# A change to a kernel

A Trainium2 kernel in raw Bass. Each change is traced through the code before it is run; then its result is given, and at the end why.

## The inputs

From the reference program:

~~~python
kernel_name = 'mk_perceiver_d2_seqx_r4_4dc64f'
~~~

The reference program's inputs, by name, type and shape:

~~~text
x: float32 [16, 64, 256]
ctx_1024: float32 [16, 1601, 256]
L0_xattn_Wq: float32 [256, 256]
L0_xattn_bq: float32 [256]
L0_xattn_Wk: float32 [256, 256]
L0_xattn_bk: float32 [256]
L0_xattn_Wv: float32 [256, 256]
L0_xattn_bv: float32 [256]
L0_attn_in_proj_w: float32 [1024, 256]
L0_attn_in_proj_b: float32 [1024]
L0_attn_conv_w: float32 [512, 1, 4]
L0_attn_conv_b: float32 [512]
L0_attn_x_proj_w: float32 [48, 512]
L0_attn_dt_proj_w: float32 [512, 16]
L0_attn_dt_proj_b: float32 [512]
L0_attn_A_log: float32 [512, 16]
L0_attn_D_param: float32 [512]
L0_attn_out_proj_w: float32 [256, 512]
L0_attn_out_proj_b: float32 [256]
L0_ffn_W_fc: float32 [1024, 256]
L0_ffn_W_proj: float32 [256, 1024]
L1_xattn_Wq: float32 [256, 256]
L1_xattn_bq: float32 [256]
L1_xattn_Wk: float32 [256, 256]
L1_xattn_bk: float32 [256]
L1_xattn_Wv: float32 [256, 256]
L1_xattn_bv: float32 [256]
L1_xattn_Wo: float32 [256, 256]
L1_xattn_bo: float32 [256]
L1_attn_Wq: float32 [256, 256]
L1_attn_bq: float32 [256]
L1_attn_Wk: float32 [256, 256]
L1_attn_bk: float32 [256]
L1_attn_Wv: float32 [256, 256]
L1_attn_bv: float32 [256]
L1_attn_Wo: float32 [256, 256]
L1_attn_bo: float32 [256]
L1_attn_Wtq: float32 [2, 256]
L1_attn_btq: float32 [2]
L1_attn_Wfq: float32 [256, 2]
L1_attn_bfq: float32 [256]
L1_ffn_gate_w: float32 [256, 8]
L1_ffn_gate_b: float32 [8]
L1_ffn_w1: float32 [8, 256, 256]
L1_ffn_b1: float32 [8, 256]
L1_ffn_w2: float32 [8, 256, 256]
L1_ffn_b2: float32 [8, 256]
~~~

## The kernel

This version passes the check below. Parts that the changes do not touch are left out, as marked.

~~~python
from contextlib import ExitStack
import numpy as np
import concourse.bass as bass
from concourse import mybir
F32 = mybir.dt.float32
F32R = mybir.dt.float32r
BF16 = mybir.dt.bfloat16
U32 = mybir.dt.uint32
ALU = mybir.AluOpType
ACT = mybir.ActivationFunctionType
AX = mybir.AxisListType
P = 128
B, L, D = 16, 64, 256
LK = 1601
TOK = B * L
TILES = TOK // P
KD = D // P
HALF = 512
EPS = 1e-5
NEG = -3.0e38
ROWS = LK // P
MAIN = ROWS * P
REST = LK - MAIN
SC_W = [min(HALF, LK - c * HALF) for c in range(4)]
DI, DS, DTR, KC = 512, 16, 16, 4
CH = DI // P
FF = 1024
FM = FF // P
H, DH = 16, 16
HG = P // DH
DV = DH + 1
E, TOPK = 8, 2
# ... lines 33 to 44 stand in the diff
def tools(nc, ctx):
    def sb(name, shape, dt=F32):
        return ctx.enter_context(nc.sbuf_tensor(name, shape, dt))
    def ps(name, shape=(P, HALF), dt=F32):
        return ctx.enter_context(nc.psum_tensor(name, list(shape), dt))
    def sem(name):
        return ctx.enter_context(nc.semaphore(name))
    return sb, ps, sem
def col(k, name, i=0):
    a, _ = COLS[name]
    return k.cols[:, a + i:a + i + 1]
def rowvec(k, name):
    return k.rows[:, ROWV[name], :]
def tile_stats(e, k, t):
    pick = (lambda a: a[:, t, :]) if isinstance(t, int) else (lambda a: a[:, bass.ds(t, 1), :].squeeze(1))
    return e.bn_stats(pick(k.stats), pick(k.x))
def load_columns(e, k, i, r):
    e.dma_start(k.cT[r][:, :, :, :], k.ctxT[2 * i:2 * i + 2].rearrange("b (c p) n -> p b c n", p=P)
                ).then_inc(k.s_dT[r], 16)
def load_rows(e, k, i, r):
    e.dma_start(k.cN[r][:, :, :, :], k.ctx[2 * i:2 * i + 2, 0:MAIN, :].rearrange("b (p c) d -> p b c d", c=ROWS)
                ).then_inc(k.s_dN[r], 16)
def load_rest(e, k):
    e.dma_start(k.cR[0:64, :, :], k.ctx[:, MAIN:MAIN + 64, :].rearrange("b p d -> p b d")).then_inc(k.s_dR, 16)
    e.dma_start(k.cR[64:REST, :, :], k.ctx[:, MAIN + 64:LK, :].rearrange("b p d -> p b d")).then_inc(k.s_dR, 16)
NORMED = (range(0, 4), range(4, 7), range(7, 8))
def project_in(e, k, n, dst):
    c, h = n % CH, n // CH % 2
    at = (n // (2 * CH) * CH + c) * P
    for kt in range(KD):
        i = e.matmul(dst, k.w_in[:, kt, at:at + P], k.xT[:, kt, h * HALF:(h + 1) * HALF], start=kt == 0, stop=kt == 1)
    return i
def xb(k, n):
    if n % 4 >= 2:
        return k.xz[:, n % 2, :]
    t = 4 * (n // 4) + 2 * (n % 2)
    return k.xn[:, t:t + 2, :].rearrange("p t d -> p (t d)")
def cross_attention(nc, k, loads):
    scale = 1.0 / float(D) ** 0.5
    with ExitStack() as ctx:
        sb, ps, sem = tools(nc, ctx)
        qT = k.xn[:, :, :].rearrange("p t d -> p (t d)").rearrange("p (c n) -> p c n", c=KD)
# ... lines 87 to 96 left out
        on = sb("on", [P, D])
        onT = sb("onT", [P, KD, P])
        S = ps("S", [P, 4 * HALF])
# ... lines 100 to 137 left out
        bank = [S[:, i * HALF:(i + 1) * HALF] for i in range(4)]
# ... lines 139 to 158 left out
        def _(e):
            e.wait_ge(k.s_const, k.n_ident)
            def turn_first(half):
                for t in range(4 * half, 4 * half + 4):
                    e.wait_ge(s_x0, t + 1)
                    for c in range(KD):
                        i = e.transpose(bank[t // 2][:, (2 * (t % 2) + c) * P:(2 * (t % 2) + c + 1) * P],
                                        prob[half][:, (t % 4) * D + c * P:(t % 4) * D + (c + 1) * P], k.ident[:, :])
                    if t % 2:
                        i.then_inc(s_t0, 1)
            def project(half):
# ... lines 170 to 181 left out
                for t in range(4 * half, 4 * half + 4):
                    for c in range(KD):
                        i = e.matmul(X[:, t:t + 1], qT[:, c, t * P:(t + 1) * P], col(k, "bk0", c),
                                     start=c == 0, stop=c == 1)
                i.then_inc(s_qb, 1)
            def turn(i, g):
                if 4 * i + g >= 2:
                    e.wait_ge(s_te, 4 * i + g - 1)
                for c in groups[g]:
                    j = e.transpose(tps[g % 2][0:n_keys(c), (c % 4) * P:(c % 4 + 1) * P], prob[i % 2][:, keys(c)],
                                    k.ident[:, :])
                j.then_inc(s_tp, 1)
            def scores(i):
# ... lines 195 to 197 left out
                for c, w in enumerate(SC_W):
# ... lines 199 to 215 left out
            def weighted(i):
# ... lines 217 to 219 left out
                for c in range(KD):
                    j = e.transpose(X[:, c * P:(c + 1) * P], on[:, c * P:(c + 1) * P], k.ident[:, :])
# ... lines 222 to 229 left out
            def turn_normed(n):
# ... lines 231 to 236 left out
                for u in range(2):
                    for c in range(KD):
                        j = e.transpose(dst[:, (2 * u + c) * P:(2 * u + c + 1) * P],
                                        k.xn[:, 2 * n + u, c * P:(c + 1) * P], k.ident[:, :])
# ... lines 241 to 282 left out
        def _(e):
            def move(half):
                for n in range(4 * half, 4 * half + 4):
                    part, m, h = pblocks[n]
                    e.wait_ge(s_pp, n + 1)
                    if part == 0:
                        e.activation(qT[:, m, h * HALF:(h + 1) * HALF], tps[n % 2][:, :], ACT.Identity,
                                     bias=col(k, "bq0", m)).then_inc(s_pe, 1)
# ... lines 291 to 343 left out
            e.activation(xb(k, 0), bank[2], ACT.Identity, bias=col(k, "inb", 0)).then_inc(s_xb, 1)
# ... lines 345 to 347 left out
        def _(e):
# ... lines 349 to 369 left out
            e.tensor_tensor(k.x[:, :, :], k.x[:, :, :],
                            rowvec(k, "bv0").unsqueeze(1).to_broadcast([P, TILES, D]), ALU.add)
# ... lines 372 to 429 left out
                    tile_stats(e, k, i - 2).then_inc(s_st, 1)
                if i == TILES:
                    deviations(1)
                if i <= TILES:
                    e.reciprocal(rinv[:, :], total[(i - 1) % 2][:, :]).then_inc(s_ri, 1)
                    e.wait_ge(s_ri, i)
                    e.wait_ge(s_pv, i)
                    if i >= 2:
                        e.wait_ge(s_ot, i - 1)
                    e.tensor_scalar(on[:, :], O[:, 0:D], rinv[:, :], None, ALU.mult).then_inc(s_on, 1)
                if i == TILES - 1:
                    normalise(0)
                if i == TILES:
                    normalise(1)
            deviations(2)
            normalise(2)
UNITS = [(h, cp) for h in range(2) for cp in range(CH // 2)]
STEPS = len(UNITS) * DS
SLOTS = 3
def load_states(e, m, g):
    h = UNITS[2 * g // DS][0]
    n = 2 * g % DS
    rows = m.b_dram[h, n:n + 2, :].rearrange("n t -> (n t)")
    e.dma_start(m.bs[g % SLOTS][:, :, :].rearrange("p n t -> p (n t)"),
                rows.unsqueeze(0).to_broadcast([P, 2 * HALF])).then_inc(m.s_bs[g % SLOTS], 16)
def mamba(nc, k, m, loads):
    with ExitStack() as ctx:
        sb, ps, sem = tools(nc, ctx)
        NB = 3
        Q = 2 * P
        dbu = [sb(f"dbu{i}", [P, 2, HALF]) for i in range(NB)]
        weighed = [sb(f"weighed{i}", [P, 4 * Q]) for i in range(2)]
        acc = [sb(f"yacc{i}", [P, Q]) for i in range(2)]
        ysb = k.xz[:, :, :].rearrange("p i n -> p (i n)")
        CT = sb("CT", [P, TILES, 2 * DS])
        S = [k.xn[:, 4:8, :].rearrange("p t d -> p (t d)")] + [k.w_in[:, i, :] for i in range(2)]
        NS = len(S)
        A = [ps(f"A{i}", [P, 2 * HALF]) for i in range(2)]
        Y = ps("Y", [P, 2 * HALF])
        T = ps("T", [P, 2 * HALF])
        acc4 = [weighed[1][:, r * HALF:(r + 1) * HALF].rearrange("p (b l) -> p b l", l=L) for r in range(2)]
# ... lines 471 to 476 stand in the diff
        s_cv = sem("m_cv")
        s_xe = sem("m_xe")
        s_rz = sem("m_rz")
        s_dl = sem("m_dl")
        s_du = sem("m_du")
        s_dup = sem("m_dup")
        s_dg = sem("m_dg")
        s_z = sem("n_z")
        s_A = sem("n_A")
        s_bu = sem("n_bu")
        s_h = sem("n_h")
        s_t = sem("n_t")
        s_e0 = sem("n_e0")
        s_e1 = sem("n_e1")
        s_q = sem("n_q")
        s_y = sem("n_y")
        s_yf = sem("n_yf")
        s_yc = sem("n_yc")
        s_tt = sem("n_tt")
        s_yg = sem("n_yg")
        s_o = sem("n_o")
        s_xa = sem("n_xa")
        s_vp = sem("n_vp")
        s_vo = sem("n_vo")
        block = ctx.enter_context(nc.Block())
        pe_steps = ([("in", n) for n in range(1, 8)] + [("xj", 0), ("in", 8), ("in", 9), ("dt", 0), ("dt", 1), ("in", 10),
                    ("dt", 2), ("dt", 3), ("in", 11), ("xj", 1), ("in", 12), ("dt", 4), ("dt", 5), ("in", 13), ("dt", 6),
                    ("dt", 7), ("in", 14), ("in", 15), ("CT", 0), ("vo", 0), ("vo", 1)])
        ac_steps = [("xb", 1), ("u", 0), ("xb", 2), ("xb", 3), ("u", 1), ("xb", 4), ("u", 2), ("xb", 5), ("xb", 6), ("u", 3),
                    ("xb", 7), ("u", 4), ("u", 5), ("gate", 0), ("gate", 1), ("u", 6), ("abs", 0), ("abs", 1), ("gate", 2),
                    ("abs", 2), ("abs", 3), ("u", 7), ("gate", 3), ("gate", 4), ("abs", 4), ("abs", 5), ("gate", 5),
                    ("abs", 6), ("abs", 7), ("gate", 6), ("gate", 7), ("exp", 1), ("exp", 0), ("ln", 0), ("ln", 1), ("ln", 2),
                    ("neg", 0), ("CT", 0)]
        pe_at = {step: i + 1 for i, step in enumerate(pe_steps)}
        ac_at = {step: i + 1 for i, step in enumerate(ac_steps)}
        halves = [m.delta[:, :, h * HALF:(h + 1) * HALF] for h in range(2)]
        def out(t, n):
            return A[t // 4][:, (t % 4) * D:(t % 4 + n) * D]
        def landed(s):
            return m.s_bs[(s // 2) % SLOTS], 16 * (s // 2 // SLOTS + 1)
        def half(a, u):
# ... lines 518 to 523 left out
        def c_of(s, q):
            return CT[:, 4 * UNITS[s // DS][0] + q, DS + s % DS:DS + s % DS + 1]
        def turned(s):
            u, n = divmod(s, DS)
            return (u - 1, (n - 4) // 2) if u and n in (4, 6) else None
        @block.sync
        def _(e):
            loads(e)
            e.wait_ge(s_xe, 2)
            e.dma_start(m.b_dram.rearrange("h n t -> n h t"), m.bc[32:32 + DS, :].rearrange("n (h t) -> n h t", h=2)
# ... lines 534 to 541 left out
        def _(e):
            def add_parts(c):
                e.wait_ge(s_fa, ac_at["ln", 2])
# ... lines 545 to 553 left out
            for s in range(STEPS):
# ... lines 555 to 560 left out
                if s % DS == 0:
                    u = s // DS
# ... lines 563 to 571 left out
                e.tensor_tensor(dbu[s % NB][:, :, :], half(m.du, s // DS), row, ALU.mult).then_inc(s_bu, 1)
        @block.scalar
        def _(e):
            by_batch = lambda a: a.rearrange("p (b l) -> p b l", l=L)[:, :, 1:L]
            def gate_part(n):
                c, h = n % CH, n // CH
                e.wait_ge(s_fp, pe_at["in", 8 + n])
                e.activation(m.sres[:, c, h * HALF:(h + 1) * HALF], zp[n % 4], ACT.Silu,
                             bias=col(k, "inb", CH + c)).then_inc(s_fa, 1)
            def keep_block(n):
                e.wait_ge(s_fp, pe_at["in", n])
                if n >= 6:
                    e.wait_ge(s_cv, 4 * (n - 4) + 4)
                e.activation(xb(k, n), zp[n % 4], ACT.Identity, bias=col(k, "inb", n % CH)).then_inc(s_fa, 1)
            def silu_u(n):
                c, h = n % CH, n // CH
                e.wait_ge(s_cv, 4 * n + 4)
                e.activation(m.u[:, c, h * HALF:(h + 1) * HALF].rearrange("p (b l) -> p b l", l=L),
                             acc4[n % 2][:, :, :], ACT.Silu).then_inc(s_fa, 1)
            def absolute(n):
                e.wait_ge(s_fp, pe_at["dt", n])
                e.activation(halves[n // CH][:, n % CH, :], dq[n % 2], ACT.Abs, bias=col(k, "dtb", n % CH)
                             ).then_inc(s_fa, 1)
# ... lines 595 to 625 left out
            e.wait_ge(s_rz, 2 * CH)
            e.wait_ge(s_fa, ac_at["abs", 7])
            a0, aw = COLS["alog"]
            e.activation(expA[:, :], k.cols[:, a0:a0 + aw], ACT.Exp).then_inc(s_fa, 1)
            e.activation(m.delta[:, :, :], m.delta[:, :, :], ACT.Exp, scale=-1.0).then_inc(s_fa, 1)
            e.wait_ge(s_fa, ac_at["exp", 0])
            for part in (halves[0][:, 0:2, :], halves[0][:, 2:4, :], halves[1]):
                e.activation(part, part, ACT.Ln, bias=1.0).then_inc(s_fa, 1)
            e.mul(m.negA[:, :, :].rearrange("p c n -> p (c n)"), expA[:, :], -1.0).then_inc(s_fa, 1)
            e.wait_ge(s_fa, ac_at["neg", 0])
            def decays(s):
                (h, cp), n = UNITS[s // DS], s % DS
                if s in (0, DS):
                    e.wait_ge(s_dl, 2 * (s // DS + 1))
                if s in (2 * DS, 3 * DS):
                    e.wait_ge(s_dup, 4 * (s // DS - 1))
                if s >= 2:
                    e.wait_ge(s_h, s - 1)
                for j in range(2):
                    c = 2 * cp + j
                    i = e.activation(by_batch(A[s % 2][:, j * HALF:(j + 1) * HALF]),
                                     by_batch(m.delta[:, c, h * HALF:(h + 1) * HALF]), ACT.Exp,
                                     scale=m.negA[:, c, n:n + 1])
                i.then_inc(s_A, 1)
            def weigh(s, b):
                e.wait_ge(s_t, 2 * s + b + 1)
                if s >= 2:
                    e.wait_ge(s_y, 2 * (s - 2) + b + 1)
                for q in (2 * b, 2 * b + 1):
                    if q < 3 or not on_dve(s):
                        i = e.activation(weighed[s % 2][:, q * Q:(q + 1) * Q], T[:, q * Q:(q + 1) * Q], ACT.Copy,
                                         scale=c_of(s, q))
                i.then_inc((s_e0, s_e1)[b], 1)
            def keep_sum(u, b):
                e.wait_ge(s_y, 2 * ((u + 1) * DS - 1) + b + 1)
                if b:
                    e.wait_ge(s_yf, u + 1)
                if u:
                    e.wait_ge(s_tt, 2 * u)
                w = slice(0, 2 * Q) if b == 0 else slice(2 * Q, 3 * Q)
                e.activation(ysb[:, w], Y[:, w], ACT.Copy).then_inc(s_yc, 1)
            e.wait_ge(s_z, 2)
# ... lines 668 to 673 stand in the diff
            for s in range(STEPS):
                if s + 2 < STEPS:
                    decays(s + 2)
                weigh(s, 1)
                u = s // DS - 1
                first = u >= 0 and s % DS == 0
                if first:
                    keep_sum(u, 0)
                weigh(s, 0)
                if first:
                    keep_sum(u, 1)
            for b in range(2):
                keep_sum(len(UNITS) - 1, b)
            e.wait_ge(s_vp, 3)
            e.activation(k.sd2[:, 0:2], k.veps2[:, 0:2], ACT.Sqrt)
        @block.vector
        def _(e):
            def convolve(n):
                c, r = n % CH, n % 2
                x = xb(k, n).rearrange("p (b l) -> p b l", l=L)
                if n:
                    e.wait_ge(s_fa, ac_at["xb", n])
                if n >= 2:
                    e.wait_ge(s_fa, ac_at["u", n - 2])
                for j in range(KC):
                    tap = col(k, "convw", c * KC + KC - 1 - j)
                    if j == 0:
                        e.tensor_scalar(acc4[r][:, :, :], x, tap, col(k, "convb", c), ALU.mult, ALU.add).then_inc(s_cv, 1)
                    else:
                        e.wait_ge(s_cv, 4 * n + j)
                        e.scalar_tensor_tensor(acc4[r][:, :, j:L], x[:, :, 0:L - j], tap, acc4[r][:, :, j:L],
                                               ALU.mult, ALU.add).then_inc(s_cv, 1)
            def keep_rows(h):
                hs = slice(h * HALF, (h + 1) * HALF)
                e.wait_ge(s_fp, pe_at["xj", h])
                e.tensor_copy(dtr[:, hs], xq[h][0:DTR, :])
                e.tensor_copy(m.bc[32:64, hs], xq[h][32:64, :]).then_inc(s_xe, 1)
            def positive(n):
                e.wait_ge(s_fp, pe_at["dt", n])
                e.wait_ge(s_fa, ac_at["abs", n])
                e.tensor_scalar(m.du[:, n % CH, n // CH * HALF:(n // CH + 1) * HALF], dq[n % 2],
                                col(k, "dtb", n % CH), 0.0, ALU.add, ALU.max).then_inc(s_rz, 1)
            def add_parts(c):
                e.wait_ge(s_fa, ac_at["ln", c // 2])
                hs = slice(0, HALF)
                e.tensor_tensor(m.delta[:, c, hs], m.delta[:, c, hs], m.du[:, c, hs], ALU.add).then_inc(s_dl, 1)
            for n in range(6):
                convolve(n)
            keep_rows(0)
            convolve(6)
            positive(0)
            positive(1)
            convolve(7)
            positive(2)
            positive(3)
            keep_rows(1)
            for c in range(CH):
                i = e.tensor_scalar(m.diagD[:, c, :], k.ident[:, :], col(k, "dpar", c), None, ALU.mult)
            i.then_inc(s_dg, 1)
            for n in range(CH, 2 * CH):
                positive(n)
            e.wait_ge(k.s_rows, 16)
            e.tensor_tensor(k.x[:, :, :], k.x[:, :, :],
                            rowvec(k, "outb").unsqueeze(1).to_broadcast([P, TILES, D]), ALU.add)
            e.wait_ge(s_fa, ac_at["abs", 7])
            e.wait_ge(s_rz, 2 * CH)
            e.wait_ge(s_xe, 2)
# ... lines 741 to 749 stand in the diff
                e.wait_ge(s_dl, c + 1)
                e.tensor_tensor(m.du[:, c, 0:HALF], m.delta[:, c, 0:HALF], m.u[:, c, 0:HALF], ALU.mult).then_inc(s_du, 1)
            for c in range(2, CH):
                add_parts(c)
            e.wait_ge(s_z, 2)
            def scan(s):
                e.wait_ge(s_A, s + 1)
                e.wait_ge(s_bu, s + 1)
                if s >= NS:
                    e.wait_ge(s_t, 2 * (s - NS) + 2)
                e.tensor_tensor_scan(S[s % NS], A[s % 2][:, :], dbu[s % NB][:, :, :].rearrange("p c n -> p (c n)"),
                                     0.0, ALU.mult, ALU.add).then_inc(s_h, 1)
            def weigh(s):
                u, n = divmod(s, DS)
                e.wait_ge(s_fa, ac_at["CT", 0])
                e.wait_ge(s_t, 2 * s + 2)
                e.wait_ge(s_e1, s + 1)
                src = T[:, 3 * Q:4 * Q]
                if n == 0:
                    i = e.tensor_scalar(acc[u % 2][:, :], src, c_of(s, 3), None, ALU.mult)
                else:
                    e.wait_ge(s_q, dve_before(s))
                    i = e.scalar_tensor_tensor(acc[u % 2][:, :], src, c_of(s, 3), acc[u % 2][:, :], ALU.mult, ALU.add)
                i.then_inc(s_q, 1)
            def close(u):
                last = (u + 1) * DS
                e.wait_ge(s_q, dve_before(last))
                e.wait_ge(s_y, 2 * last)
                if u:
                    e.wait_ge(s_tt, 2 * u)
                e.tensor_tensor(ysb[:, 3 * Q:4 * Q], acc[u % 2][:, :], Y[:, 3 * Q:4 * Q], ALU.add).then_inc(s_yf, 1)
            def gate(u, j):
                e.wait_ge(s_tt, 2 * u + j + 1)
                b = j if u == len(UNITS) - 1 else 0
                g = half(m.sres, u)[:, j, :]
                h, cp = UNITS[u]
                dst = k.gated[:, 2 * cp + j, :] if h else g
                e.tensor_tensor(dst, T[:, b * HALF:(b + 1) * HALF], g, ALU.mult).then_inc(s_yg, 1)
            scan(0)
            for s in range(STEPS):
                if s + 1 < STEPS:
# ... lines 791 to 793 left out
                if s and s % DS == 0:
                    close(s // DS - 1)
# ... lines 796 to 817 left out
        def _(e):
# ... lines 819 to 827 left out
            def turn(s, b):
                if b == 0:
# ... lines 830 to 834 left out
                    if s == 0:
                        e.wait_ge(s_fa, ac_at["CT", 0])
                        e.wait_ge(s_vo, 2)
# ... lines 838 to 840 left out
                for q in (2 * b, 2 * b + 1):
                    for j in range(2):
                        i = e.transpose(T[:, q * Q + j * P:q * Q + (j + 1) * P],
                                        S[s % NS][:, j * HALF + q * P:j * HALF + (q + 1) * P], k.ident[:, :])
                i.then_inc(s_t, 1)
            def add(s, b):
                u = s // DS
                if s % DS == 0 and u:
# ... lines 849 to 851 left out
                e.matmul(Y[:, w], k.ident[:, :], weighed[s % 2][:, w], start=False, stop=True, skip_group_check=True
                         ).then_inc(s_y, 1)
            def turn_sum(u, j):
# ... lines 855 to 857 left out
                for q in range(4):
                    i = e.transpose(T[:, b * HALF + q * P:b * HALF + (q + 1) * P], ysb[:, q * Q + j * P:q * Q + (j + 1) * P],
                                    k.ident[:, :])
                i.then_inc(s_tt, 1)
            def out_proj(t):
                for c in range(CH):
# ... lines 864 to 868 left out
            def project(n):
                if n >= 5:
                    e.wait_ge(s_fa, ac_at[("xb", n - 4) if n < 12 else ("gate", n - 12)])
                project_in(e, k, n, zp[n % 4]).then_inc(s_fp, 1)
            def x_proj(h):
                e.wait_ge(s_fa, ac_at["u", CH * h + CH - 1])
                for c in range(CH):
                    i = e.matmul(xq[h][0:64, :], k.w_xp[:, c, :], m.u[:, c, h * HALF:(h + 1) * HALF],
                                 start=c == 0, stop=c == CH - 1)
                i.then_inc(s_fp, 1)
            def dt_proj(n):
                h, c = n // CH, n % CH
                e.wait_ge(s_xe, h + 1)
                if n >= 2:
                    e.wait_ge(s_fa, ac_at["abs", n - 2])
                    e.wait_ge(s_rz, n - 1)
                e.matmul(dq[n % 2], k.w_dt[:, c * P:(c + 1) * P], dtr[:, h * HALF:(h + 1) * HALF],
                         start=True, stop=True).then_inc(s_fp, 1)
            for n in range(1, 8):
                project(n)
            x_proj(0)
            project(8)
            project(9)
            dt_proj(0)
            dt_proj(1)
            project(10)
            dt_proj(2)
            dt_proj(3)
            project(11)
            x_proj(1)
            project(12)
            dt_proj(4)
            dt_proj(5)
            project(13)
            dt_proj(6)
            dt_proj(7)
            project(14)
            project(15)
            e.wait_ge(s_fa, ac_at["gate", 2 * CH - 1])
            e.wait_ge(s_xe, 2)
            e.wait_ge(s_dg, 1)
            for t in range(TILES):
# ... lines 911 to 926 stand in the diff
                    turn(s, b)
                if s:
                    for b in range(2):
                        add(s - 1, b)
                if turned(s):
                    e.wait_ge(s_e0, s + 1)
                    turn_sum(*turned(s))
            e.wait_ge(s_yg, 2 * (len(UNITS) - 2))
            out_proj(0)
            for b in range(2):
                add(STEPS - 1, b)
            out_proj(1)
            e.wait_ge(s_e1, STEPS)
            e.wait_ge(s_q, dve_before(STEPS))
            for j in range(2):
                turn_sum(len(UNITS) - 1, j)
            for t in range(2, TILES // 2):
                out_proj(t)
QUARTERS = 4
QT = 2 * P
OPS = 14
SPAN = 32
HC = H * SPAN // P
LEAD = 3
def ffn_and_heads(nc, k):
    beta, thr, spikes = 0.9, 1.0, 5
    scale = float(DH) ** -0.5
    with ExitStack() as ctx:
        sb, ps, sem = tools(nc, ctx)
        r_sb = [sb(f"r{i}", [P, 2, QT]) for i in range(2)]
        hT = [sb(f"fhT{i}", [P, FM, QT]) for i in range(2)]
        y = [sb(f"y{i}", [P, 2 * D]) for i in range(2)]
        mem = [sb(f"mem{i}", [P, 2 * D]) for i in range(2)]
        drive, cnt = (k.xz[:, i, :] for i in range(2))
        bvT = sb("bvT", [P, KD, P])
        cvec = sb("cvec", [P, D])
        mv3 = sb("mv3", [P, TILES, 2])
        veps3 = sb("veps3", [P, TILES])
        sd3 = sb("sd3", [P, TILES])
        rstd3 = sb("rstd3", [P, TILES])
        s_d = sem("f_d")
        s_fp = sem("f_pe")
        s_fa = sem("f_act")
# ... lines 970 to 984 left out
        on = sb("hon", [P, D])
# ... lines 986 to 990 left out
        S = [ps(f"hS{i}", [P, 2 * HALF]) for i in range(2)]
        T = [ps(f"hT{i}") for i in range(2)]
# ... lines 993 to 1040 left out
        pe_steps = [("out", 2), ("t2", 0), ("t2", 1), *fc(0), ("t2", 2), ("out", 3), ("cb", 0), ("pr", 0), ("kp", 0), ("vp", 0),
                    ("cb", 1), *fc(1), ("t2", 3), ("pr", 1), *fc(2), ("t3", 0), ("pr", 2), *fc(3), ("t3", 1), ("pr", 3),
                    ("kp", 1), ("vp", 1), ("t3", 2), ("kp", 2), ("vp", 2), ("kp", 3), ("vp", 3), ("t3", 3),
                    ("qp",), ("row",), ("qk", 0), ("sum",), ("qk", 1), ("sumsq",), ("qk", 2), ("qk", 3)]
        ac_steps = [("r2", 1), ("x2", 0), ("x2", 1), ("r2", 2), *sq(0), ("x2", 2), ("cv", 0), ("r2", 3), ("y", 0), ("v", 0),
                    *sq(1), ("x2", 3), ("r3", 0), ("y", 1), *sq(2), ("x3", 0), ("r3", 1), ("y", 2), *sq(3), ("x3", 1),
                    ("r3", 2), ("y", 3), ("v", 1), ("x3", 2), ("v", 2), ("v", 3), ("r3", 3), ("x3", 3),
                    ("nrm",), ("qk", 0), ("qk", 1), ("std",), ("qk", 2), ("qk", 3)]
# ... lines 1049 to 1054 left out
        pe_at, ac_at, ve_at = ({step: i + 1 for i, step in enumerate(steps)} for steps in (pe_steps, ac_steps, ve_steps))
# ... lines 1056 to 1061 left out
        def _(e):
            for p in range(QUARTERS):
                e.wait_ge(s_fa, ac_at["v", p])
# ... lines 1065 to 1070 left out
        def _(e):
# ... lines 1072 to 1074 left out
            done = lambda ins, *name: mark(ins, pe_at, "pe", s_fp, *name)
            ac = lambda *name: e.wait_ge(s_fa, ac_at[name])
            ve = lambda *name: e.wait_ge(s_fv, ve_at[name])
            def out_proj(g):
                bank = normed[g]
                for u in range(2):
                    t = 2 * g + u - HT
                    for c in range(CH):
                        j = e.matmul(bank[:, u * D:(u + 1) * D], k.gated[:, c, t * P:(t + 1) * P], k.w_out[:, c, :],
                                     start=c == 0, stop=c == CH - 1)
                done(j, "out", g)
            def turn_normed2(q):
                ve("xn2", q)
                for u in range(2):
                    for c in range(KD):
                        j = e.transpose(normed[q][:, (2 * u + c) * P:(2 * u + c + 1) * P],
                                        k.xn[:, 2 * q + u, c * P:(c + 1) * P], k.ident[:, :])
                done(j, "t2", q)
            def turn_value_bias():
                ac("x2", 1)
                for c in range(KD):
                    j = e.transpose(X[:, c * P:(c + 1) * P], rowvec(k, "bv4")[:, c * P:(c + 1) * P], k.ident[:, :])
                done(j, "cb", 0)
            def project_value_bias():
                ac("cv", 0)
                for c in range(KD):
                    j = e.matmul(X[:, D:2 * D], bvT[:, c, :], k.w4[3][:, c, :], start=c == 0, stop=c == 1)
# ... lines 1102 to 1135 left out
            def turn_normed3(q):
# ... lines 1137 to 1140 left out
                for t in (2 * q, 2 * q + 1):
                    for c in range(KD):
                        j = e.transpose(T[0][:, (2 * (t % 2) + c) * P:(2 * (t % 2) + c + 1) * P],
                                        k.xn[:, t, c * P:(c + 1) * P], k.ident[:, :])
# ... lines 1145 to 1156 left out
            def turn_rotated(t, part):
# ... lines 1158 to 1167 left out
                for c in range(HC):
                    at = part * H + c * P // SPAN
                    j = e.transpose(T[1][:, c * P:(c + 1) * P],
                                    rot[t % 2][:, at:at + P // SPAN, :].rearrange("p h d -> p (h d)"), k.ident[:, :])
# ... lines 1172 to 1196 left out
            def turn(t, g):
# ... lines 1198 to 1202 left out
                for u in range(4):
                    h = 2 * (4 * g + u)
                    j = e.transpose(T[0][:, u * P:(u + 1) * P], sm[t % 2][:, h:h + 2, :].rearrange("p h n -> p (h n)"),
                                    k.ident[:, :])
# ... lines 1207 to 1220 left out
            def turn_out(t):
# ... lines 1222 to 1227 left out
                for g in range(KD):
                    j = e.transpose(T[1][:, g * P:(g + 1) * P], on[:, g * P:(g + 1) * P], k.ident[:, :])
# ... lines 1230 to 1238 left out
            def turn_normed(n):
# ... lines 1240 to 1244 left out
                for t in (2 * n, 2 * n + 1):
                    for c in range(KD):
                        j = e.transpose(T[1][:, (2 * (t % 2) + c) * P:(2 * (t % 2) + c + 1) * P],
                                        k.xn[:, t, c * P:(c + 1) * P], k.ident[:, :])
# ... lines 1249 to 1272 left out
            def phases():
# ... lines 1274 to 1276 left out
                for t in range(HT):
                    for c in range(KD):
                        j = e.matmul(SUMS[:, 2 * t:2 * t + 2], k.xT[:, c, t * P:(t + 1) * P], k.w5v[:, c, D:D + 2],
                                     start=c == 0, stop=c == 1)
                done(j, "qp")
            def project_phase(n):
# ... lines 1283 to 1285 left out
                elif n >= 2:
                    ac("qk", n - 2)
                for c in range(KD):
                    j = e.matmul(QK[m], k.w5[w][:, c, m * P:(m + 1) * P], k.xT[:, c, 0:HALF], start=c == 0, stop=c == 1)
                done(j, "qk", n)
# ... lines 1291 to 1354 left out
        def _(e):
            done = lambda ins, *name: mark(ins, ac_at, "ac", s_fa, *name)
            pe = lambda *name: e.wait_ge(s_fp, pe_at[name])
# ... lines 1358 to 1366 left out
            def squares(q):
                for n in range(FM // 2):
                    p = q * (FM // 2) + n
                    pe("fc", p)
                    if p >= 2:
                        e.wait_ge(s_fa, ac_at["sq", p - 2])
# ... lines 1373 to 1375 left out
                    e.wait_ge(s_fa, ac_at["re", p])
# ... lines 1377 to 1444 left out
            def move_phase(n):
                w, m = n // 2, n % 2
                pe("qk", n)
                done(e.activation((k.w_in[:, m, 0:HALF], k.kT[:, m, :])[w], QK[m], ACT.Identity,
                                  bias=col(k, ("bq5", "bk5")[w], m)), "qk", n)
# ... lines 1450 to 1456 left out
            done(e.activation(bvT[:, :, :], X[:, 0:D].rearrange("p (c n) -> p c n", c=KD), ACT.Copy), "cv", 0)
# ... lines 1458 to 1499 left out
        def _(e):
# ... lines 1501 to 1505 left out
            e.wait_ge(s_fp, pe_at["out", 3])
# ... lines 1507 to 1540 left out
        def _(e):
            bias = rowvec(k, "bq4").rearrange("p (h d) -> p h d", d=DH)
            e.wait_ge(k.s_w4, k.n_w4)
            pe = lambda *name: e.wait_ge(s_fp, pe_at[name])
            ac = lambda *name: e.wait_ge(s_fa, ac_at[name])
# ... lines 1546 to 1622 left out
            def keys(p):
                pe("kp", p)
                done(e.tensor_tensor(k.qkb[:, 2 * p:2 * p + 2, H:2 * H, :], O[:, :].rearrange("p (u h d) -> p u h d", u=2, d=DH),
                                     rowvec(k, "bk4").rearrange("p (h d) -> p h d", d=DH).unsqueeze(1).to_broadcast(
# ... lines 1627 to 1758 left out
            done(e.tensor_tensor(cvec[:, :], X[:, D:2 * D], rowvec(k, "bo4"), ALU.add), "cvec", 0)
# ... lines 1760 to 1804 left out
def phase_and_experts(nc, k, out):
    scale = 1.0 / float(D) ** 0.5
    n_pairs = float(L * L)
    with ExitStack() as ctx:
# ... lines 1809 to 1882 left out
        pe_steps = [("scores", 0), ("reT", 0), ("v", 0, 0), ("pT", 0), ("v", 0, 1), ("pf", 0, 0), ("pf", 0, 1), ("pv", 0, 0),
                    ("pv", 0, 1), ("qp",), ("qk", 0), ("qk", 1), ("row",), ("qk", 2), ("qk", 3),
                    ("v", 1, 0), ("v", 1, 1), ("sum",), ("scores", 1), ("sumsq",), ("reT", 1),
                    ("pT", 1), ("pf", 1, 0), ("pf", 1, 1), ("pv", 1, 0), ("pv", 1, 1)]
        ac_steps = [("reT", 0), ("exp0", 0), ("exp", 0), ("v", 0, 0), ("pT", 0), ("v", 0, 1), ("qk", 0), ("qk", 1), ("nrm",),
                    ("qk", 2), ("qk", 3), ("v", 1, 0), ("v", 1, 1), ("std",), ("reT", 1), ("exp0", 1), ("exp", 1), ("pT", 1)]
# ... lines 1889 to 1895 left out
        pe_at, ac_at, ve_at = ({step: i + 1 for i, step in enumerate(steps)} for steps in (pe_steps, ac_steps, ve_steps))
# ... lines 1897 to 1920 left out
        def _(e):
            done = lambda ins, *name: mark(ins, pe_at, "pe", s_pe, *name)
            ac = lambda *name: e.wait_ge(s_ac, ac_at[name])
            ve = lambda *name: e.wait_ge(s_ve, ve_at[name])
            def phases():
                ve("masked", 0)
                for t in tiles_of(1):
                    for c in range(KD):
                        i = e.matmul(BK[SUMS][:, 2 * t:2 * t + 2], k.xT[:, c, t * P:(t + 1) * P], k.w5v[:, c, D:D + 2],
                                     start=c == 0, stop=c == 1)
                done(i, "qp")
            def project(n):
                w, m = n // 2, n % 2
                if n >= 2:
                    ac("qk", n - 2)
                for c in range(KD):
                    i = e.matmul(BK[QK[n]][:, :], k.w5[w][:, c, m * P:(m + 1) * P], k.xT[:, c, HALF:TOK], start=c == 0, stop=c == 1)
                done(i, "qk", n)
# ... lines 1939 to 1948 left out
            def scores(h):
                if h:
                    ac("qk", 3)
                    ac("v", 1, 1)
                for u, t in enumerate(tiles_of(h)):
# ... lines 1954 to 1960 left out
            def turn_phases(h):
# ... lines 1962 to 1964 left out
                for u, t in enumerate(tiles_of(h)):
                    i = e.transpose(BK[RE[h]][0:5, u * P:(u + 1) * P], re[:, t, :], k.ident[:, :])
                done(i, "reT", h)
            def values(h, g):
                if h:
                    ac("qk", 2 + g)
                for u in range(2):
                    t = HT * h + 2 * g + u
                    for c in range(KD):
                        i = e.matmul(BK[VB[h][g]][:, u * D:(u + 1) * D], k.xT[:, c, t * P:(t + 1) * P], k.w5v[:, c, 0:D],
                                     start=c == 0, stop=c == 1)
                done(i, "v", h, g)
            def project_phase(h, g):
# ... lines 1978 to 1980 left out
                for u in range(2):
                    t = HT * h + 2 * g + u
                    i = e.matmul(BK[PF[h][g]][:, u * D:(u + 1) * D], reT[:, t * P:(t + 1) * P], k.wfq[:, :], start=True, stop=True)
                done(i, "pf", h, g)
            def turn(h):
# ... lines 1986 to 1988 left out
                for u, t in enumerate(tiles_of(h)):
                    i = e.transpose(BK[PT[h]][:, u * P:(u + 1) * P], pb[:, t, :], k.ident[:, :])
# ... lines 1991 to 2000 left out
            def turn_normed(h, g):
                e.wait_ge(s_xn, HT * h + 2 * g + 2)
                for u in range(2):
                    for c in range(KD):
                        i = e.transpose(BK[XN[h][g]][:, (2 * u + c) * P:(2 * u + c + 1) * P],
                                        k.xn[:, HT * h + 2 * g + u, c * P:(c + 1) * P], k.ident[:, :])
                i.then_inc(s_tp, 1)
            def scores_of_experts(h):
# ... lines 2009 to 2012 left out
                for u, t in enumerate(tiles_of(h)):
# ... lines 2014 to 2017 left out
            def product(dst, hi, lo, w_hi, w_lo, first, last):
                for i, (a, b) in enumerate(((hi, w_hi), (hi, w_lo), (lo, w_hi))):
# ... lines 2020 to 2045 left out
            def turn_shares(h):
# ... lines 2047 to 2051 left out
                for u, t in enumerate(tiles_of(h)):
                    i = e.transpose(BK[CB[h]][0:E, u * P:(u + 1) * P], comb[:, t, :], k.ident[:, :])
# ... lines 2054 to 2137 left out
        def _(e):
            done = lambda ins, *name: mark(ins, ac_at, "ac", s_ac, *name)
            pe = lambda *name: e.wait_ge(s_pe, pe_at[name])
# ... lines 2141 to 2144 left out
            def move(n):
                w, m = n // 2, n % 2
                pe("qk", n)
                dst = (qT[:, m, HALF:TOK], kT[1][:, m, :])[w]
                done(e.activation(dst, BK[QK[n]][:, :], ACT.Identity, bias=col(k, ("bq5", "bk5")[w], m)), "qk", n)
# ... lines 2150 to 2183 left out
            def rectify(n):
                h, x = divmod(n, E)
                for m in range(KD):
# ... lines 2187 to 2191 left out
                    for dst in (hid[m][:, :], h_hi[n % 2][:, m, :]):
                        i = e.activation(dst, HB[m][:, :], ACT.Relu, bias=col(k, "b1", 2 * x + m))
# ... lines 2194 to 2197 left out
            e.activation(warm[:, :], k.ident[:, 0:1], ACT.Exp)
# ... lines 2199 to 2203 left out
            e.activation(warm[:, :], k.ident[:, 0:1], ACT.Sqrt)
# ... lines 2205 to 2257 left out
        def _(e):
            pe = lambda *name: e.wait_ge(s_pe, pe_at[name])
            ac = lambda *name: e.wait_ge(s_ac, ac_at[name])
# ... lines 2261 to 2477 left out
def perceiver(nc, t, out):
    with ExitStack() as ctx:
# ... lines 2480 to 2485 left out
        k.ident = sb("ident", [P, P])
        k.cols = sb("cols", [P, NCOLS])
        k.rows = sb("rows", [P, NROWS, D])
        k.b_dram = nc.dram_tensor("b_rows", (2, DS, HALF), F32, kind="Internal").ap()
# ... lines 2490 to 2498 left out
        k.wfq = sb("wfq", [5, D])
# ... lines 2500 to 2514 left out
        k.s_rows, k.s_const, k.s_w0, k.s_wv = (sem(n) for n in ("s_rows", "s_const", "s_w0", "s_wv"))
# ... lines 2516 to 2520 left out
        k.w_xp = sb("w_xp", [P, CH, 64])
        k.w_dt = sb("w_dt", [DTR, DI])
        k.w_out = sb("w_out", [P, CH, D])
# ... lines 2524 to 2536 left out
        def early_loads(e):
# ... lines 2538 to 2540 left out
            e.dma_start(k.w_xp[:, :, 32:64], t["w_xp"][:, DTR:DTR + 2 * DS].rearrange("(c p) n -> p c n", p=P)
# ... lines 2542 to 2544 left out
            load_vectors(e, 1, NROWS, k.s_rows)
            e.dma_start(k.trig[:, :, :], t["trig"]).then_inc(k.s_w4, 16)
            e.dma_start(k.wfq[1:3, :], t["wfq"]).then_inc(k.s_w5, 16)
            e.dma_start(k.wfq[3:5, :], t["rows"][ROWV["bo5"]:ROWV["bfq"] + 1]).then_inc(k.s_w5, 16)
# ... lines 2549 to 2552 left out
        with nc.Block() as block:
# ... lines 2554 to 2569 left out
            def _(e):
                e.wait_ge(k.s_const, k.n_const)
                e.tensor_scalar(k.masked16[:, :], k.causal[:, :], -NEG, NEG, ALU.mult, ALU.add)
                e.tensor_copy(k.ident16[:, :], k.ident[:, :])
            @block.gpsimd
            def _(e):
# ... lines 2576 to 2585 left out
                chain(e.memset(k.ident[:, :], 0.0))
                keep(k.ident[:, :], ALU.not_equal, 1.0, 0, [[-1, P]], 1)
# ... lines 2588 to 2605 left out
        k.w5v = sb4("w5v", [P, KD, D + 2])
        k.w5 = [k.w5v[:, :, 0:D] if i == 2 else sb4(f"w5{i}", [P, KD, D]) for i in range(4)]
# ... lines 2608 to 2619 left out
        def late_weights(e):
# ... lines 2621 to 2624 left out
            e.dma_start(k.w5v[:, :, D:D + 2], t["wtq"].rearrange("(c p) n -> p c n", p=P)).then_inc(k.s_w5, 16)
            for i in range(4):
                e.dma_start(k.w5[i][:, :, :], t[f"w5{i}"].rearrange("(c p) n -> p c n", p=P)).then_inc(k.s_w5, 16)
# ... lines 2628 to 2632 left out
        k.gated = sb3("gated", [P, CH, HALF])
        with ExitStack() as mctx:
            sb, _, _ = tools(nc, mctx)
            m = Names()
            m.b_dram = k.b_dram
            m.bc = k.xn[0:64, 0:4, :].rearrange("p t d -> p (t d)")
            m.u, m.sres, m.delta, m.du = (sb(n, [P, CH, TOK]) for n in ("u", "sres", "delta", "du"))
            m.diagD = sb("diagD", [P, CH, P])
            m.negA = sb("negA", [P, CH, DS])
            m.bs = [sb(f"bs{i}", [P, 2, HALF]) for i in range(SLOTS)]
            m.s_bs = [sem(f"n_bs{i}") for i in range(SLOTS)]
            mamba(nc, k, m, late_weights)
        with ExitStack() as wctx:
            sb, _, _ = tools(nc, wctx)
            k.qkb = sb("qkb", [P, TILES, 2 * H, DH])
            k.vx = sb("vx", [P, TILES, H, DV])
            k.vs = sb("vs", [P, TILES, H, DV])
            k.s_vs = [sem(f"s_vs{p}") for p in range(2)]
            ffn_and_heads(nc, k)
        ctx3.close()
        with ExitStack() as ectx:
            sb, _, _ = tools(nc, ectx)
            k.w_experts = (t["w1"], t["w2"])
            k.raw = [sb(f"raw_w{r}", [P, KD, D]) for r in range(SLOTS_W)]
            k.w_hi = [sb(f"w_hi{x}", [P, 2, KD, D], F32R) for x in range(E)]
            k.w_lo = [sb(f"w_lo{x}", [P, 2, KD, D], F32R) for x in range(E)]
            k.x_hi, k.x_lo = (sb(n, [P, KD, TOK], F32R) for n in ("x_hi", "x_lo"))
            k.s_w = [sem(f"e_w{i}") for i in range(SLOTS_W)]
            phase_and_experts(nc, k, out)
def rotary():
    half = DH // 2
    inv = (1.0 / 10000.0 ** (np.arange(half, dtype=np.float32) / half)).astype(np.float32)
    ang = np.arange(L, dtype=np.float32)[:, None] * inv[None, :]
    cos, sin = np.cos(ang), np.sin(ang)
    table = np.stack([np.concatenate([cos, cos], 1), np.concatenate([-sin, sin], 1)], 1)
    return np.concatenate([table, table], 0).astype(np.float32)
def layout(inputs):
    a = {n: np.asarray(v) for n, v in inputs.items()}
    T = np.transpose
    cols = [T(a["L0_xattn_bq"].reshape(2, P)), T(a["L0_xattn_bk"].reshape(2, P)),
            T(a["L0_attn_in_proj_b"].reshape(8, P)),
            T(a["L0_attn_conv_w"].reshape(4, P, 4), (1, 0, 2)).reshape(P, 16),
            T(a["L0_attn_conv_b"].reshape(4, P)), T(a["L0_attn_dt_proj_b"].reshape(4, P)),
# ... lines 2676 to 2684 stand in the diff
        "w_in": T(a["L0_attn_in_proj_w"]), "w_xp": T(a["L0_attn_x_proj_w"]),
# ... lines 2686 to 2692 stand in the diff
        "wq0": a["L0_xattn_Wq"], "wk0T": T(a["L0_xattn_Wk"]), "wv0": a["L0_xattn_Wv"],
    }
def kernel(**inputs):
    import concourse.bacc as _bacc
    from concourse.bass_utils import run_bass_kernel_spmd as _run
    nc = _bacc.Bacc("TRN2", target_bir_lowering=False, num_devices=1)
    arrays, args = {}, {}
    for name, v in layout(inputs).items():
        v = np.ascontiguousarray(v)
        arrays[f"in_{name}"] = v
        args[name] = nc.dram_tensor(f"in_{name}", v.shape, mybir.dt.from_np(v.dtype), kind="ExternalInput").ap()
    out = nc.dram_tensor("out_dram", (B, L, D), F32, kind="ExternalOutput").ap()
    perceiver(nc, args, out)
    r = _run(nc, [arrays], core_ids=[0])
    return r.results[0]["out_dram"]
~~~

## The check

Each version is built for the chip and then run in the instruction-level simulator with its race detector on. The run must end, and the outputs must be finite and agree with the reference within bounds. A version can fail by a data race, a semaphore race, a deadlock, NaN or inf, wrong values, a read of memory that it has not written, or a refusal by the build. The simulator fills memory that was never written with NaN and refuses most reads of bytes that still belong to an earlier tile.

## Change 1, to the kernel above

~~~diff
--- before.py
+++ after.py
@@ -33,12 +33,11 @@
 COLS = {}
 _n = 0
 for _name, _w in (("bq0", 2), ("bk0", 2), ("inb", 8), ("convw", 16), ("convb", 4), ("dtb", 4),
-                  ("dpar", 4), ("alog", 64), ("bq5", 2), ("bk5", 2), ("b1", 16),
-                  ("bv5", 2)):
+                  ("dpar", 4), ("alog", 64), ("bq5", 2), ("bk5", 2), ("b1", 16)):
     COLS[_name] = (_n, _w)
     _n += _w
 NCOLS = _n
-ROWV = {n: i for i, n in enumerate(("bv0", "outb", "bq4", "bk4", "bv4", "bo4", "bo5", "bfq"))}
+ROWV = {n: i for i, n in enumerate(("bv0", "outb", "bq4", "bk4", "bv4", "bo4", "bv5", "bo5", "bfq"))}
 NROWS = len(ROWV)
 class Names:
     pass
@@ -471,6 +470,8 @@
         expA = sb("expA", [P, CH * DS])
         dtr = weighed[0][0:DTR, :]
         zp = [a[:, i * HALF:(i + 1) * HALF] for a in (Y, T) for i in range(2)]
+        spare = T[:, TILES * 2 * DS:HALF]
+        vT, bvT = weighed[1][:, 0:HALF], weighed[1][:, HALF:HALF + KD]
         xq, dq = ([a[:, i * HALF:(i + 1) * HALF] for i in range(2)] for a in A)
         s_fp = sem("m_fp")
         s_fa = sem("m_fa")
@@ -668,6 +669,7 @@
             decays(0)
             decays(1)
             e.wait_ge(s_fp, pe_at["CT", 0])
+            e.wait_ge(s_vo, 2)
             e.activation(CT[:, :, :], T[:, 0:TILES * 2 * DS].rearrange("p (t n) -> p t n", n=2 * DS), ACT.Copy
                          ).then_inc(s_fa, 1)
             e.wait_ge(s_fa, ac_at["CT", 0])
@@ -741,9 +743,12 @@
             for r in range(2):
                 e.memset(A[r].rearrange("p (b l) -> p b l", l=L)[:, :, 0], 0.0).then_inc(s_z, 1)
             e.wait_ge(s_fp, pe_at["vo", 0])
+            e.wait_ge(s_fa, ac_at["u", 2 * CH - 1])
+            e.tensor_copy(bvT, spare[:, 0:KD])
+            e.tensor_copy(vT, T[:, HALF:2 * HALF]).then_inc(s_vo, 1)
+            e.wait_ge(s_fp, pe_at["vo", 1])
+            e.tensor_copy(k.wfq[0:1, :], spare[0:1, 0:D])
             e.tensor_copy(k.w5v[:, :, 0:D], T[:, HALF:2 * HALF].rearrange("p (c n) -> p c n", c=KD)).then_inc(s_vo, 1)
-            e.wait_ge(s_fp, pe_at["vo", 1])
-            e.tensor_copy(k.wfq[0:1, :], T[0:1, HALF:HALF + D]).then_inc(s_vo, 1)
             for c in range(2):
                 add_parts(c)
             for c in range(2):
@@ -911,16 +916,24 @@
                 i = e.transpose(T[:, t * 2 * DS:(t + 1) * 2 * DS], m.bc[32:64, t * P:(t + 1) * P], k.ident[32:64, 32:64])
             i.then_inc(s_fp, 1)
             e.wait_ge(k.s_w5, k.n_w5)
-            for j in range(KD):
-                for c in range(KD):
-                    i = e.matmul(T[:, HALF + j * D:HALF + (j + 1) * D], k.w5v[:, c, j * P:(j + 1) * P], k.w5[3][:, c, :],
-                                 start=c == 0, stop=c == 1)
+            e.wait_ge(k.s_rows, 16)
+            for c in range(KD):
+                for j in range(KD):
+                    e.transpose(T[:, HALF + c * D + j * P:HALF + c * D + (j + 1) * P], k.w5v[:, j, c * P:(c + 1) * P],
+                                k.ident[:, :])
+            e.wait_ge(s_fp, pe_at["CT", 0])
+            for c in range(KD):
+                i = e.matmul(spare[:, c:c + 1], rowvec(k, "bv5")[0:1, c * P:(c + 1) * P], k.ident[0:1, 0:1], start=True, stop=True)
             i.then_inc(s_fp, 1)
             for b in range(2):
                 open_sum(0, b)
             e.wait_ge(s_vo, 1)
+            for j in range(KD):
+                for c in range(KD):
+                    e.matmul(T[:, HALF + j * D:HALF + (j + 1) * D], vT[:, c * D + j * P:c * D + (j + 1) * P], k.w5[3][:, c, :],
+                             start=c == 0, stop=c == 1)
             for c in range(KD):
-                i = e.matmul(T[0:1, HALF:HALF + D], col(k, "bv5", c), k.w5[3][:, c, :], start=c == 0, stop=c == 1)
+                i = e.matmul(spare[0:1, 0:D], bvT[:, c:c + 1], k.w5[3][:, c, :], start=c == 0, stop=c == 1)
             i.then_inc(s_fp, 1)
             for s in range(STEPS):
                 for b in range(2):
@@ -2676,9 +2689,9 @@
             T(a["L0_attn_D_param"].reshape(4, P)),
             T(a["L0_attn_A_log"].reshape(4, P, 16), (1, 0, 2)).reshape(P, 64),
             T(a["L1_attn_bq"].reshape(2, P)), T(a["L1_attn_bk"].reshape(2, P)),
-            T(a["L1_ffn_b1"].reshape(16, P)), T(a["L1_attn_bv"].reshape(2, P))]
+            T(a["L1_ffn_b1"].reshape(16, P))]
     rows = [a[n] for n in ("L0_xattn_bv", "L0_attn_out_proj_b", "L1_xattn_bq", "L1_xattn_bk", "L1_xattn_bv",
-                           "L1_xattn_bo", "L1_attn_bo", "L1_attn_bfq")]
+                           "L1_xattn_bo", "L1_attn_bv", "L1_attn_bo", "L1_attn_bfq")]
     return {
         "x": a["x"], "ctx": a["ctx_1024"], "ctxT": T(a["ctx_1024"], (0, 2, 1)),
         "cols": np.concatenate(cols, axis=1), "rows": np.stack(rows),
@@ -2686,7 +2699,7 @@
         "w_dt": T(a["L0_attn_dt_proj_w"]), "w_out": T(a["L0_attn_out_proj_w"]),
         "w_fc": T(a["L0_ffn_W_fc"]), "w_pr": T(a["L0_ffn_W_proj"]),
         **{f"w4{i}": T(a[f"L1_xattn_W{c}"]) for i, c in enumerate("qkvo")}, "trig": rotary(),
-        **{f"w5{i}": T(a[f"L1_attn_W{c}"]) for i, c in enumerate("qk")}, "w52": a["L1_attn_Wv"], "w53": T(a["L1_attn_Wo"]),
+        **{f"w5{i}": T(a[f"L1_attn_W{c}"]) for i, c in enumerate("qkvo")},
         "wtq": T(a["L1_attn_Wtq"]), "wfq": T(a["L1_attn_Wfq"]), "btq": a["L1_attn_btq"],
         "wg": a["L1_ffn_gate_w"], "gateb": a["L1_ffn_gate_b"], "b2": a["L1_ffn_b2"],
         "w1": a["L1_ffn_w1"], "w2": a["L1_ffn_w2"],
~~~

### Trace

1. The diff, hunk by hunk.
- Constants: `bv5` leaves COLS (NCOLS falls by 2) and enters ROWV at index 6, so NROWS is 9, `bo5` 7 and `bfq` 8.
- `mamba` names: `spare = T[:, 256:512]`, `vT = weighed[1][:, 0:512]`, `bvT = weighed[1][:, 512:514]`.
- ACT: `e.wait_ge(s_vo, 2)` before the CT copy.
- DVE: four copies instead of two, with a wait for `("u", 7)`. The `s_vo` increments sit on the `vT` and `w5v` copies.
- PE: a wait on `s_rows`, four transposes into T bank 1, an own wait for CT, two K=1 matmuls into `spare`, then after `s_vo` 1 the product and a bias row into `spare`.
- `layout`: `bv5` moves to rows, and `w52` becomes `T(Wv)`.

2. Names and tables. The row order in `layout` is bv0, outb, bq4, bk4, bv4, bo4, bv5, bo5, bfq, equal to ROWV. `t["rows"][ROWV["bo5"]:ROWV["bfq"]+1]` is rows 7 and 8, still two rows for `k.wfq[3:5, :]`. Both printed uses of `col(k, "bv5", c)` are gone or replaced. Row 6 is filled by `load_vectors(e, 1, NROWS, k.s_rows)`, and PE now waits `s_rows` at 16, the value DVE uses before it reads `outb`. The bytes exist before the K=1 matmul.

3. Values of the product. Old: `w5v[:, c, :]` held Wv rows cP to cP+127. New: `w5v[p, j, cP+q]` is Wv^T[jP+p, cP+q]. The transpose puts at T column 512 + cD + jP + p, partition q, the value Wv[cP+q, jP+p]. For c=1, j=0 the target is columns 768:896. The copy to `vT` drops 512, so `vT[:, c*D + j*P:...]` is exactly the old lhsT. The moving operand `k.w5[3][:, c, :]` is still T(Wo). The groups run j outer, c inner, with start at c=0, so each 256-column group closes before the next begins in bank 1. The second group's start clears bits only, not the finished data, as the Trainium skill's PSUM page states. The result is the same matrix.

4. Values of the bias. For c: lhsT is [1, 128] of bv5, rhs is ident[0,0] = 1, output [128, 1] in T column 256+c. `bvT[:, c:c+1]` then equals the old column. Both K=1 matmuls have start=True over one bank, and the second clears bits, not column 256. CT data in columns 0:256 also stays. The final `spare[0:1, 0:D]` spans T columns 256:512 and starts after DVE has read columns 256 and 257.

5. Do two row tiles of PE collide in bank 0? The CT transposes use `m.bc[32:64]`, row tile 32, and the K=1 matmuls use row 0. PSUM page: different row tiles may not write one bank at once. `e.wait_ge(s_fp, pe_at["CT", 0])` stands between, and the last CT transpose makes that increment just before. The transposes in between write bank 1. All eight CT transposes precede in program order and matmuls complete in order. The wait closes this. The later K=128 bias row follows `s_vo` 1, which implies vo 0 finished.

6. DVE against PE on T. DVE waits for `("vo", 0)`, whose increment is now on the last K=1 matmul, later than all four transposes. It reads bank 0 for `bvT`, then bank 1 for `vT`, and increments `s_vo` to 1. PE between these writes only through `open_sum(0, b)`. Its body is left out, but its position relative to both waits is the old one. PE then writes bank 1 and bank 0 only after `s_vo` 1. The `bvT` copy carries no increment of its own, but it precedes the `vT` copy on the strict FIFO DVE queue, and `keep_rows` relies on the same form. Next DVE waits for `("vo", 1)`, reads `spare[0:1]` and bank 1, and raises `s_vo` to 2. `turn(0, 0)` waits for `s_vo` 2 before PE overwrites T.

7. ACT on bank 0. Could the CT copy read bank 0 while PE writes `spare` or DVE reads it? Both engines would be in that bank. The added `s_vo` 2 comes after the bias row matmul and after the `spare[0:1]` copy in DVE order, so neither overlaps. The earlier readers of T, the last of them the gates, are finished by PE's wait for `("gate", 7)`, which precedes every write here.

8. Does the new ACT wait close a cycle? ACT first does `decays(0)`, which waits `s_dl` 2. Those increments come from `add_parts` on DVE, placed after both `s_vo` increments. So `s_vo` is already 2 when ACT arrives. DVE needs `("vo", 0)` and `("vo", 1)` from PE, and PE needs `s_rows`, `s_w5`, its own CT count, the opening sums, and `s_vo` 1. None needs ACT's CT copy. The DVE wait for `("u", 7)` is already covered by the earlier wait for `("abs", 7)`. The `pe_steps` order CT, vo 0, vo 1 still matches three increments. No cycle.

9. Lifetime of `weighed[1]`. It also holds `acc4`: r=0 in columns 0:512, r=1 in 512:1024. The last readers are u 6 and u 7 on ACT, and the DVE wait covers both. Its next writer is ACT `weigh(1, 1)`, after `s_t` reaches 4, which PE raises by turns issued after the vo 1 matmuls. In-order PE completion means `vT` and `bvT` are read by then. `dtr` lies in `weighed[0]` and is not touched.

10. `w5v` reuse. DVE overwrites `w5v[:, :, 0:D]` after vo 1, while the transposes that read it ended by vo 0. Columns D:D+2 stay. `k.wfq[0:1, :]` is still partition 0, apart from the DMA rows 1 to 4.

11. Legality. The fp32 transposes are 128 by 128 into fp32 PSUM. The outputs [128, 1] and [1, 256] stay in bank 0. K=1 has both operands at partition 0. Each DVE copy has one PSUM input. The sizes of the SBUF tensors grow by 1024 - 8 = 1016 bytes per partition. The total cannot be formed, since many allocations are left out.

12. Weighing. No fault follows from the printed lines. The riskiest new access is PE and DVE traffic in T bank 0 beside ACT's CT copy, closed by `e.wait_ge(s_vo, 2)`, with the row-tile overlap closed by the own wait on CT. The remaining doubt is the unseen space total and the body of `open_sum`. The forecast is a pass.

Verdict before the run: it passes the check (chance of passing: 88 in 100).

### Result

The version passed the check. It also gave the right result on a Trainium2 chip.

## Why change 1 passed

A near version failed with a data race:

~~~text
PsumBankConflict: PSUM bank conflict (core 0): PE WRITE(T) and the earlier PE WRITE(T) both use PSUM bank 6, partitions 0-31, and nothing orders them: the earlier instruction is PE instruction #592 and engine PE is only synchronized with PE instructions through #584. PSUM collision: two Tensor Engine matmuls from different row tiles (stationary operands at SBUF partitions 32 and 0, tiling mode 32x128) write the same PSUM bank quadrant (partitions 0-127 and 0-127) without ordering. The PE array runs different row tiles of one tiling mode concurrently; on trn2 this is NRT error 1004 (PSUM_COLLISION) at 4 or more fp32 columns per matmul and silently wrong sums at 1-2 columns.
[cut]
~~~

From that version to this one:

~~~diff
--- before.py
+++ after.py
@@ -922,4 +922,5 @@
                     e.transpose(T[:, HALF + c * D + j * P:HALF + c * D + (j + 1) * P], k.w5v[:, j, c * P:(c + 1) * P],
                                 k.ident[:, :])
+            e.wait_ge(s_fp, pe_at["CT", 0])
             for c in range(KD):
                 i = e.matmul(spare[:, c:c + 1], rowvec(k, "bv5")[0:1, c * P:(c + 1) * P], k.ident[0:1, 0:1], start=True, stop=True)
~~~

The easiest place to break was T's first bank, which the message calls bank 6. The eight CT transposes take `m.bc[32:64, ...]` against `k.ident[32:64, 32:64]`, so they run in row tile 32 and write T columns 0:256. The new K=1 matmuls into `spare[:, c:c + 1]` start at partition 0 and write columns 256 and 257 of the same bank. Disjoint columns do not help. By the Trainium skill's PSUM page and the message, different row tiles of one tiling mode must not write one bank quadrant unordered.

`e.wait_ge(s_fp, pe_at["CT", 0])`, placed before the K=1 loop, makes PE wait for the increment on the last CT transpose. The near version differs by that line alone and fails with stationary operands "at SBUF partitions 32 and 0". The message numbers only the earlier instruction, PE #592. The pair is likely the last CT transpose and the first K=1 matmul. The four transposes between them write T's other bank and carry no wait on CT.

The later traffic is ordered too. PE overwrites `spare` only after `s_vo` 1. ACT reads CT only after `e.wait_ge(s_vo, 2)`, which follows DVE's last read of `spare`. No run shows the near version on a chip. Whether the full-height transposes in between would separate the two writes there is not run.

The trace in hindsight. The forecast was right. Step 5 decided it: it found the row tiles at 32 and 0 in one bank and named the exact line that the near version lacks.

Step 2 is false in "Both printed uses of `col(k, "bv5", c)` are gone or replaced": the printed code has one such use, the bias matmul, and it is removed.

Steps 6 and 12 leaned on the left-out body of `open_sum`, and step 11 on a space total that cannot be formed. The passing run settles both doubts for the build and the simulator, and the right result on the chip agrees. Step 8 also shows that `s_dl` 2 already implies `s_vo` 2, so the added ACT wait makes explicit an order that held through `add_parts`; a run without it is not run.

To carry over. When a small-K matmul is added to a PSUM bank that transposes from another start partition also write, compare the row tiles and the tiling modes. Where different row tiles of one tiling mode write one bank quadrant, look for a wait or an explicit drain that covers the earlier write, even though both are on the Tensor engine and use disjoint columns.
